# A change to a kernel

A Trainium2 kernel in raw Bass. Each change is traced through the code before it is run; then its result is given, and at the end why.

## The inputs

From the reference program:

~~~python
kernel_name = 'mk_early_fusion_d2_tok_img1024_r4_3ce176'
~~~

The reference program's inputs, by name, type and shape:

~~~text
x: float32 [8, 64, 256, 4]
txt: float32 [8, 32, 256]
L0_tok_Wq_w: float32 [64, 64]
L0_tok_Wq_b: float32 [64]
L0_tok_Wk_w: float32 [64, 64]
L0_tok_Wk_b: float32 [64]
L0_tok_Wv_w: float32 [64, 64]
L0_tok_Wv_b: float32 [64]
L0_tok_w_bias: float32 [256, 256]
L0_tok_out_w: float32 [256, 256]
L0_tok_out_b: float32 [256]
L0_tok_ln_g: float32 [256]
L0_tok_ln_b: float32 [256]
L0_tok_local_mask: bool [256, 256]
L0_attn_W_Q: float32 [512, 256]
L0_attn_W_K: float32 [512, 256]
L0_attn_W_V: float32 [512, 256]
L0_attn_W_g_w: float32 [512, 256]
L0_attn_W_g_b: float32 [512]
L0_attn_W_O: float32 [256, 512]
L0_attn_decay_log: float32 [8]
L0_ffn_weight: float32 [256, 256]
L1_attn_w_qkv: float32 [768, 256]
L1_attn_w_conv1: float32 [256]
L1_ffn_gate_w: float32 [8, 256]
L1_ffn_W1: float32 [8, 384, 256]
L1_ffn_W2: float32 [8, 256, 192]
L1_ffn_Ws1: float32 [768, 256]
L1_ffn_Ws2: float32 [256, 384]
~~~

## The kernel

This version passes the check below. Parts that the changes do not touch are left out, as marked.

~~~python
from contextlib import ExitStack
import concourse.bass as bass
from concourse import mybir
F32 = mybir.dt.float32
F32R = mybir.dt.float32r
BF16 = mybir.dt.bfloat16
U8 = mybir.dt.uint8
U32 = mybir.dt.uint32
ALU = mybir.AluOpType
ACT = mybir.ActivationFunctionType
AX = mybir.AxisListType
P = 128
B, F, L, H0 = 8, 64, 256, 4
TXT = 32
D = 256
T = L + TXT
NT = 3
TP = NT * P
ROWS = (P, P, TXT)
NQ = P // TXT
NI = B * T // P
NGR = NI // NT
HA, DK = 8, 64
QR = P // (HA // 2)
DA = HA * DK
E, HE, HS = 8, 192, 384
# ... lines 27 to 31 left out
FC = D // P
WIDTHS = (T, T - P, 2 * TXT)
SCORE_COLS = sum(WIDTHS)
def ge(eng, sem, value):
    if isinstance(value, int) and value <= 0:
        return
    eng.wait_ge(sem, value)
class Steps:
    def __init__(self, eng, sem, start):
        self.eng, self.sem, self.n = eng, sem, start
    def __call__(self, ins):
        self.n = self.n + 1
        ins.then_inc(self.sem, 1)
# ... lines 45 to 61 left out
def token_mixer(nc, g, ins):
    with ExitStack() as ctx:
        def sb(name, shape, dt=F32):
            return ctx.enter_context(nc.sbuf_tensor(name, shape, dt))
        def sem(name):
            return ctx.enter_context(nc.semaphore(name))
        ps = g["ps"]
        hres = g["hres"]
        ident, gam = g["ident"], g["gam"]
# ... lines 71 to 87 left out
        yt = sb("a_yt", [P, FC, L])
# ... lines 89 to 125 left out
        hi_done = sem("a_hi_done")
# ... lines 127 to 142 left out
        def _(sp):
# ... lines 144 to 156 left out
            sp.dma_start(draw[:], row_broadcast(ins["decay_log"], HA)).then_inc(gam_in, 16)
            for i, n in enumerate("qkv"):
                sp.dma_start(wqkv[0:F, i * F:(i + 1) * F], ins[f"w{n}_t"]).then_inc(w_in, 16)
                sp.dma_start(wqkv[F:F + 1, i * F:(i + 1) * F],
                             ins[f"b{n}"].rearrange("(a n) -> a n", a=1)).then_inc(w_in, 16)
            sp.dma_start(ewt[:], ins["w_bias_t"].rearrange("(s p) t -> p s t", p=P)).then_inc(ew_in, 16)
            sp.dma_start(mask8[:], ins["mask_t"].rearrange("(s p) t -> p s t", p=P)).then_inc(ew_in, 16)
            sp.dma_start(outb[:], row_broadcast(ins["out_b"], D)).then_inc(ln_in, 16)
            sp.dma_start(outw[:], ins["out_w"].rearrange("(c p) n -> p c n", p=P)).then_inc(ln_in, 16)
            sp.dma_start(lng[:], row_broadcast(ins["ln_g"], D)).then_inc(ln_in, 16)
            sp.dma_start(lnb[:], row_broadcast(ins["ln_b"], D)).then_inc(ln_in, 16)
            load_flat(0)
            load_x(1)
            for i, n in enumerate(("W_Q_t", "W_K_t", "W_V_t", "W_g_t")):
                sp.dma_start(stage[:, :, i * DA:(i + 1) * DA],
                             ins[n].rearrange("(c p) n -> p c n", p=P)).then_inc(attw_in, 16)
# ... lines 173 to 178 left out
            sp.dma_start(g["wo"][:], ins["W_O_t"].rearrange("(c p) n -> p c n", p=P)).then_inc(later_in, 16)
            for e in range(E):
                sp.dma_start(g["w1raw"][:, :, e * 2 * HE:(e + 1) * 2 * HE],
                             ins["W1_t"][e].rearrange("(c p) n -> p c n", p=P)).then_inc(later_in, 16)
                sp.dma_start(g["w2"][:, :, e, :],
                             ins["W2_t"][e].rearrange("(c p) n -> p c n", p=HE // 2)).then_inc(later_in, 16)
            sp.dma_start(g["w1raw"][:, :, E * 2 * HE:],
                         ins["Ws1_t"].rearrange("(c p) n -> p c n", p=P)).then_inc(later_in, 16)
            sp.dma_start(g["ws2"][:], ins["Ws2_t"].rearrange("(c p) n -> p c n", p=P)).then_inc(later_in, 16)
# ... lines 188 to 234 left out
            def step(b, s1, s2, s3):
                if s1:
                    qkv_products(b + 2)
                if s3:
                    turn(b)
                if s2:
                    sums(b + 1)
                if s3:
                    project(b)
            skewed(pe, step)
        @block.scalar
        def _(act):
# ... lines 247 to 265 left out
            def copy_yt(b):
                act.wait_ge(turned, b + 1)
                ge(act, out_done, b)
                nc.scalar.copy(yt[:].rearrange("p c l -> p (c l)"), ps[:, 6, :]).then_inc(yt_done, 1)
            def step(b, s1, s2, s3):
                if s3:
                    copy_yt(b)
                if s1:
                    exps(b + 2)
                if s3:
                    if isinstance(b, int) and b == 0:
                        act.wait_ge(attw_in, 16 * 4)
                    nc.scalar.copy(part_of(g["wa_hi"], b), part_of(stage, b)).then_inc(hi_done, 1)
            skewed(act, step)
        @block.vector
        def _(dve):
# ... lines 282 to 284 left out
            step(nc.vector.tensor_scalar(gam[:], gam[:], 1.0, None, ALU.add))
# ... lines 286 to 296 left out
            def divide(b):
                step = Steps(dve, y_steps, b * 2 + 2)
                dve.wait_ge(nd_done, b + 1)
                step(nc.vector.scalar_tensor_tensor(out=den[:], in0=eq[:, b % 2], scalar=1.0,
                                                    in1=ps[:, 4:6, D:2 * D], op0=ALU.add, op1=ALU.mult))
# ... lines 302 to 304 left out
            def norm(b):
# ... lines 306 to 309 left out
                nc.vector.tensor_tensor(hp[:].rearrange("p t f -> p (t f)"), ps[:, 7, :],
                                        xb[:].rearrange("p t f -> p (t f)"), ALU.add).then_inc(hp_done, 1)
                dve.wait_ge(hp_done, b + 1)
                for t in range(2):
                    last = nc.vector.bn_stats(stats[:, t, :], hp[:, t, :])
                step(last)
                nc.vector.memset(tick[:], 0.0)
                for t in range(2):
                    last = nc.vector.bn_aggr(mv[:, t, :], stats[:, t, :])
                step(last)
                nc.vector.tensor_scalar(ve[:], mv[:, :, 1:2], LN_EPS, None, ALU.add).then_inc(var_done, 1)
                dve.wait_ge(rstd_done, b + 1)
                ge(dve, gain_steps, 2 * b)
                for t in range(2):
                    last = nc.vector.tensor_scalar(hn[:, t, :], hp[:, t, :], mv[:, t, 0:1], rstd[:, t, :],
                                                   ALU.subtract, ALU.mult)
                last.then_inc(hn_done, 1)
            def step(b, s1, s2, s3):
                if s1:
                    weigh(b + 2)
                if s2:
                    divide(b + 1)
                if s3:
                    norm(b)
            skewed(dve, step)
        @block.gpsimd
        def _(pool):
# ... lines 337 to 340 left out
            for i in range(2 * B, NI):
                first = (i - 2 * B) * NQ
                pool.dma_start(hres[:, i, :], ins["txt"][first:first + NQ].rearrange("q r f -> (q r) f")
                               ).then_inc(txt_in, 16)
            def add_bias(b):
# ... lines 346 to 349 left out
                nc.gpsimd.tensor_tensor(xb[:], xfl[:], twice(outb), ALU.add).then_inc(xb_done, 1)
# ... lines 351 to 354 left out
            def gain(b):
# ... lines 356 to 358 left out
                nc.gpsimd.tensor_tensor(hres[:, bass.ds(b * 2, 2), :] if not isinstance(b, int) else
                                        hres[:, b * 2:b * 2 + 2, :], hn[:], twice(lnb),
                                        ALU.add).then_inc(gain_steps, 1)
            def split(b):
                pool.wait_ge(hi_done, b + 1)
                nc.gpsimd.tensor_tensor(part_of(g["wa_lo"], b), part_of(stage, b),
                                        part_of(g["wa_hi"], b).bitcast(F32), ALU.subtract)
            add_bias(0)
            nc.gpsimd.memset(g["decay"][:, :, SCORE_COLS - 2 * TXT:SCORE_COLS - TXT], 0.0)
            for h in range(HA):
                pool.wait_ge(decay_set, h + 1)
                nc.gpsimd.affine_select(out=g["decay"][:, h, 0:T], in_=g["decay"][:, h, 0:T],
# ... lines 371 to 373 left out
                nc.gpsimd.tensor_copy(g["decay"][:, h, T:T + P + TXT],
                                      g["decay"][:, h, 0:P + TXT]).then_inc(pool_done, 1)
                nc.gpsimd.tensor_copy(g["decay"][:, h, SCORE_COLS - TXT:SCORE_COLS],
                                      g["decay"][:, h, 0:TXT]).then_inc(pool_done, 1)
# ... lines 378 to 389 left out
def setup(nc, g):
    with ExitStack() as ctx:
# ... lines 392 to 394 left out
        def _(pool):
            nc.gpsimd.memset(g["mhalf"][:], -0.5)
            nc.gpsimd.memset(g["ident"][:], 0.0).then_inc(zeroed, 1)
            pool.wait_ge(zeroed, 1)
            nc.gpsimd.affine_select(out=g["ident"][:], in_=g["ident"][:], compare_op=ALU.not_equal,
                                    fill=1.0, base=0, pattern=[[-1, P]],
                                    channel_multiplier=1).then_inc(g["ident_ready"], 1)
def norm_stats(nc, step, tiles, stats, mv, ve, tick, var_done):
    for t, tile in enumerate(tiles):
        last = nc.vector.bn_stats(stats[:, t, :], tile)
    step(last)
    nc.vector.memset(tick[:], 0.0)
    for t in range(len(tiles)):
        last = nc.vector.bn_aggr(mv[:, t, :], stats[:, t, :])
    step(last)
    nc.vector.tensor_scalar(ve[:, 0:len(tiles)], mv[:, 0:len(tiles), 1:2], LN_EPS, None, ALU.add).then_inc(var_done, 1)
def text_rows(b):
    return slice(TXT * (b % NQ), TXT * (b % NQ) + TXT)
def text_tile(b):
    return 2 * B + b // NQ
def split_products(nc, out, x_hi, x_lo, w_hi, w_lo, start, stop):
    nc.tensor.matmul(out, x_hi, w_hi, start=start, stop=False)
    nc.tensor.matmul(out, x_hi, w_lo, start=False, stop=False)
    return nc.tensor.matmul(out, x_lo, w_hi, start=False, stop=stop)
def linear_attention(nc, g):
    with ExitStack() as ctx:
        def sb(name, shape, dt=F32):
            return ctx.enter_context(nc.sbuf_tensor(name, shape, dt))
        def sem(name):
            return ctx.enter_context(nc.semaphore(name))
        ps, hres, ident = g["ps"], g["hres"], g["ident"]
        wa_hi, wa_lo = g["wa_hi"], g["wa_lo"]
        NP = HA // 2
        NG = 3 * NP // 2
        AW = SCORE_COLS
        stats = sb("b_stats", [P, NT, 6])
        mv = sb("b_mv", [P, NT, 2])
        ve = sb("b_ve", [P, NT, 1])
        rstd = sb("b_rstd", [P, NT, 1])
        tick = sb("b_tick", [P, 1])
# ... lines 435 to 452 stand in the diff
        bg = sb("b_bg", [P, NP])
        pick = sb("b_pick", [P, P])
        spread = sb("b_spread", [P, P])
        bias_in = sem("b_bias_in")
        pick_set = sem("b_pick_set")
        tables_done = sem("b_tables_done")
# ... lines 459 to 463 left out
        hi_done = sem("b_hi_done")
# ... lines 465 to 471 left out
        v_done = sem("b_v_done")
        v_read = sem("b_v_read")
# ... lines 474 to 483 left out
        y_done = sem("b_y_done")
        y_hi_done = sem("b_y_hi_done")
        y_lo_done = sem("b_y_lo_done")
        wo_done = sem("b_wo_done")
# ... lines 488 to 493 stand in the diff
        @block.sync
        def _(sp):
            for j in range(NP):
                sp.dma_start(bg[:, j:j + 1], g["W_g_b"].rearrange("(j p a) -> j p a", p=P, a=1)[j]
# ... lines 498 to 504 stand in the diff
                ge(pe, lo_done, b)
                q = text_rows(b)
# ... lines 507 to 529 stand in the diff
                        pe.wait_ge(phi_done, NP * b + (1, 2, 4)[i - 3])
                    for k in range(2):
                        cols = 2 * i + k
                        cols += 0 if i < NP else NP
                        cols = slice(cols * P, (cols + 1) * P)
                        for fc in range(FC):
                            mm = split_products(nc, ps[:, group(i) + k, 0:T], wa_hi[:, fc, cols],
                                                wa_lo[:, fc, cols], x_hi[:, fc, 0:T], x_lo[:, fc, 0:T],
                                                fc == 0, fc == FC - 1)
                    mm.then_inc(qk_done if i < NP else gate_done, 1)
            def denominators(b):
                pe.wait_ge(gate_read, 2 * (b + 1))
                pe.wait_ge(qz_done, NP * (b + 1))
                for j in range(NP):
                    rows = slice(QR * j, QR * j + QR)
                    mm = nc.tensor.matmul(ps[rows, 5, 0:T], pick[:, rows], z[:, j, :], start=True, stop=True)
                mm.then_inc(den_done, 1)
            def spread_out(b):
                for half in range(2):
                    pe.wait_ge(rd_done, 2 * b + half + 1)
                    cols = slice(half * T // 2, (half + 1) * T // 2)
                    for j in range(NP):
                        rows = slice(QR * j, QR * j + QR)
                        mm = nc.tensor.matmul(ps[:, 2 + j, cols], spread[rows, :], rd[rows, cols],
# ... lines 554 to 556 left out
            def scores(b, j):
                if j == 0:
                    pe.wait_ge(lo_done, b + 1 if b == B - 1 else b + 2)
                elif j == 1:
                    pe.wait_ge(sg_done, 2 * (b + 1))
                else:
                    pe.wait_ge(masked, NP * b + j - 1)
# ... lines 564 to 572 stand in the diff
                mm.then_inc(score_done, 1)
# ... lines 574 to 588 stand in the diff
            def attend(b):
                scores(b, 0)
                scores(b, 1)
                for j in range(NP):
                    values(b, j)
                    if j + 2 < NP:
                        scores(b, j + 2)
            def output(b, t):
# ... lines 597 to 607 stand in the diff
                    attend(b)
                if s2:
                    projections(b + 1)
                if s3:
                    output(b, 0)
                if s2:
                    if b == -1:
                        pe.wait_ge(tables_done, 2)
                    denominators(b + 1)
                if s1:
                    turn_x(b + 2)
                if s3:
# ... lines 620 to 627 stand in the diff
            act.wait_ge(tables_done, 1)
            nc.scalar.copy(spread[:], ps[:, 7, 0:P]).then_inc(tables_done, 1)
# ... lines 630 to 640 stand in the diff
                    nc.scalar.activation(ex[:, i % 2], ps[:, group(i):group(i) + 2, 0:T], ACT.Exp
                                         ).then_inc(exp_done, 1)
                for i in range(NP, NG):
                    act.wait_ge(gate_done, 2 * b + i - NP + 1)
                    if i == NP:
                        ge(act, y_done, NP * b)
                    for k in range(2):
                        j = 2 * (i - NP) + k
                        last = nc.scalar.activation(sg[:, j, :], ps[:, group(i) + k, 0:T], ACT.Sigmoid,
                                                    bias=bg[:, j:j + 1])
                    last.then_inc(gate_read, 1)
# ... lines 652 to 664 stand in the diff
                if s2:
                    evacuate(b + 1)
                if s1:
                    split_x(b + 2)
            unrolled(step, B)
        @block.vector
        def _(dve):
            step = Steps(dve, pick_set, 0)
            for r in range(2):
                rows = slice(r * DK, (r + 1) * DK)
                last = nc.vector.tensor_copy(gpair[rows, :],
                                             g["gam"][rows, :].rearrange("p (j r) -> p j r", r=2)[:, :, r])
# ... lines 677 to 682 stand in the diff
            def norm(b):
                step = Steps(dve, ln_steps, 2 * b)
                tiles = [hres[:, 2 * b + t, :] for t in range(2)]
                if b % NQ == 0:
                    tiles.append(hres[:, text_tile(b), :])
                norm_stats(nc, step, tiles, stats, mv, ve, tick, var_done)
                dve.wait_ge(rstd_done, b + 1)
                ge(dve, x_turned, b)
                for t, tile in enumerate(tiles):
                    last = nc.vector.tensor_scalar(xn[:, t, :] if t < 2 else xn_text[:], tile, mv[:, t, 0:1],
                                                   rstd[:, t, :], ALU.subtract, ALU.mult)
                last.then_inc(xn_done, 1)
# ... lines 695 to 706 stand in the diff
                    ge(dve, num_done, NP * b + j - 1)
                    nc.vector.tensor_tensor(a[:, j % 2], ps[:, bank(j):bank(j) + 2, 0:AW],
                                            g["decay"][:, 2 * j:2 * j + 2, :], ALU.mult).then_inc(masked, 1)
                    if j > 0:
                        take(b, j - 1)
                take(b, NP - 1)
            def phi(b):
                for i in range(NP):
# ... lines 715 to 719 left out
                    nc.vector.scalar_tensor_tensor(out=qk[:, 2 * i:2 * i + 2, 0:T],
                                                   in0=ps[:, group(i):group(i) + 2, 0:T], scalar=0.0,
                                                   in1=ex[:, i % 2], op0=ALU.max,
                                                   op1=ALU.add).then_inc(phi_done, 1)
                dve.wait_ge(phi_done, NP * (b + 1))
                ge(dve, den_done, b)
                for j in range(NP):
                    nc.vector.tensor_tensor_scan(z[:, j, :], gpair[:, j:j + 1].to_broadcast([P, T]),
                                                 qk[:, NP + j, 0:T], 0.0, ALU.mult, ALU.add
                                                 ).then_inc(z_done, 1)
                for j in range(NP // 2, NP):
                    dve.wait_ge(z_done, NP * b + j + 1)
                    nc.vector.tensor_tensor(z[:, j, :], z[:, j, :], qk[:, j, 0:T], ALU.mult
# ... lines 733 to 739 stand in the diff
                dve.wait_ge(den_done, b + 1)
                ge(dve, spread_done, 2 * b)
                step(nc.vector.tensor_scalar(rd[:], ps[:, 5, 0:T], ATT_EPS, None, ALU.add))
                for half in range(2):
                    cols = slice(half * T // 2, (half + 1) * T // 2)
                    nc.vector.reciprocal(rd[:, cols], rd[:, cols]).then_inc(rd_done, 1)
            def divide(b):
                dve.wait_ge(gate_read, 2 * (b + 1))
                for i in range(2):
# ... lines 749 to 761 stand in the diff
                if s1:
                    norm(b + 2)
                if s3:
                    split_y(b)
                if s2:
                    phi(b + 1)
                    invert(b + 1)
# ... lines 769 to 779 stand in the diff
            def step(b, s1, s2, s3):
                if s1:
                    pool.wait_ge(var_done, b + 3)
                    n = NT if (b + 2) % NQ == 0 else 2
                    nc.gpsimd.tensor_tensor(rstd[:, 0:n], ve[:, 0:n],
                                            g["mhalf"][:, 0:n].rearrange("p (t a) -> p t a", a=1),
                                            ALU.pow).then_inc(rstd_done, 1)
                if s2:
                    for j in range(NP // 2):
                        pool.wait_ge(z_done, NP * (b + 1) + j + 1)
                        nc.gpsimd.tensor_tensor(z[:, j, :], z[:, j, :], qk[:, j, 0:T], ALU.mult
                                                ).then_inc(qz_done, 1)
                if b == -1:
                    pool.wait_ge(tables_done, 2)
                    nc.gpsimd.tensor_copy(wo_hi[:], g["wo"][:]).then_inc(tables_done, 1)
                    pool.wait_ge(tables_done, 3)
                    nc.gpsimd.tensor_tensor(wo_lo[:], g["wo"][:], wo_hi[:].bitcast(F32), ALU.subtract
                                            ).then_inc(tables_done, 1)
            unrolled(step, B)
def feed_forward(nc, g, ins):
    with ExitStack() as ctx:
        def sb(name, shape, dt=F32):
            return ctx.enter_context(nc.sbuf_tensor(name, shape, dt))
        def sem(name):
            return ctx.enter_context(nc.semaphore(name))
        ps, hres, ident = g["ps"], g["hres"], g["ident"]
# ... lines 806 to 838 left out
        x_hi = sb("c_x_hi", [P, FC, TP], F32R)
        x_lo = sb("c_x_lo", [P, FC, TP], F32R)
# ... lines 841 to 862 left out
        hi_done = sem("c_hi_done")
# ... lines 864 to 882 left out
        def tiles(k):
# ... lines 884 to 886 left out
        def tiles_of(b):
            return [hres[:, i, :] for i in range(NT * b, NT * b + NT)]
# ... lines 889 to 893 left out
        def _(sp):
            for n, t in (("hadamard", hraw), ("ffn_w", wf), ("Wq1", wq1)):
                sp.dma_start(t[:], ins[n].rearrange("(c p) n -> p c n", p=P)).then_inc(w_in, 16)
            for c in range(FC):
                sp.dma_start(w1c[:, c:c + 1], ins["w_conv1"].rearrange("(c p a) -> c p a", p=P, a=1)[c]
                             ).then_inc(w_in, 16)
            for n, t in (("Wk1_t", g["wk_t"]), ("Wv1", g["wv"]), ("Wv1_t", g["wv_t"]), ("gate_t", g["gate"])):
                sp.dma_start(t[:], ins[n].rearrange("(c p) n -> p c n", p=P)).then_inc(later_in, 16)
            sp.wait_ge(later_in, 16 * 4)
        @block.tensor
        def _(pe):
# ... lines 905 to 918 left out
            def turn_x(b):
                pe.wait_ge(xn_done, b + 1)
                ge(pe, hi_done, b)
                ge(pe, lo_done, b)
                for fc in range(FC):
                    for t in range(NT):
                        mm = nc.tensor.transpose(ps[:, fc, t * P:(t + 1) * P],
                                                 xn[:, t, fc * P:(fc + 1) * P], ident[:])
                mm.then_inc(x_turned, 1)
            def rotate(b):
                pe.wait_ge(hi_done, b + 1)
                pe.wait_ge(lo_done, b + 1)
                ge(pe, q_done, b)
                for t in range(NT):
                    for fc in range(FC):
                        for n, x in enumerate((x_hi, x_lo)):
# ... lines 935 to 959 left out
            def step(b, s1, s2, s3, s4):
                if s2:
                    if b == -2:
                        weights()
                        pe.wait_ge(ternt_ready, 4)
                    rotate(b + 2)
                if s4:
                    agent_sums(b)
                if s2:
                    turn_q(b + 2)
                if s1:
                    turn_x(b + 3)
                if s2:
                    ternary(b + 2)
            skewed4(step, NGR)
        @block.scalar
        def _(act):
            def weights():
# ... lines 978 to 981 left out
                nc.scalar.copy(wrow[:], ps[:, 7, 0:D]).then_inc(rows_read, 1)
                nc.scalar.copy(ub[:], ps[:, 6, 0:D]).then_inc(rows_read, 1)
                act.wait_ge(prep, 1)
            def step(b, s1, s2, s3, s4):
                if b == -2:
                    weights()
                if s2:
                    act.wait_ge(inv_done, b + 3)
                    for t in range(NT):
                        last = nc.scalar.activation(qm[:, t, :], tiles(2)[:, t, :], ACT.Identity,
                                                    bias=roundc[:], scale=xinv[:, t:t + 1])
                    last.then_inc(scaled, 1)
                    act.wait_ge(q_turned, b + 3)
                    ge(act, ff_done, b + 2)
                    nc.scalar.copy(q_t[:], q_turn[:, 0:FC * TP].rearrange("p (c f) -> p c f", c=FC)
                                   ).then_inc(qt_done, 1)
                if s1:
                    act.wait_ge(x_turned, b + 4)
                    ge(act, had_done, b + 3)
                    nc.scalar.copy(x_hi[:], ps[:, 0:2, 0:TP]).then_inc(hi_done, 1)
                if s4:
                    nc.scalar.copy(part_of(g["w1_hi"], b), part_of(g["w1raw"], b)).then_inc(w_rounded, 1)
            skewed4(step, NGR)
        @block.vector
        def _(dve):
            def weights():
# ... lines 1008 to 1015 left out
                for s, f in enumerate((0.5, -0.5)):
                    last = nc.vector.tensor_scalar(wlim[:, :, s], wsc[:], f, None, ALU.mult)
                step(last)
                for c in range(FC):
                    last = nc.vector.tensor_scalar(tneg[:, c, :], wf[:, c, :], wlim[:, c, 1:2], None, ALU.is_lt)
                step(last)
                for c in range(FC):
                    last = nc.vector.scalar_tensor_tensor(out=tern[:, c, :], in0=wf[:, c, :], scalar=wlim[:, c, 0:1],
                                                          in1=tneg[:, c, :], op0=ALU.is_gt, op1=ALU.subtract)
                last.then_inc(tern_ready, 1)
                for c in range(FC):
                    nc.vector.tensor_scalar(diag[:, c, :], ident[:], wsc[:, c:c + 1], None, ALU.mult)
                    last = nc.vector.tensor_scalar(w1b[:, c, :], ones[:], w1c[:, c:c + 1], None, ALU.mult)
                    last.then_inc(pool_prep, 1)
# ... lines 1030 to 1040 left out
            def norm(b):
                dve.wait_ge(rstd_done, b + 1)
                ge(dve, x_turned, b)
                for t in range(NT):
                    last = nc.vector.tensor_scalar(xn[:, t, :], hres[:, NT * b + t, :], mv[:, t, 0:1], rstd[:, t, :],
                                                   ALU.subtract, ALU.mult)
                last.then_inc(xn_done, 1)
            def split_x(b):
                dve.wait_ge(hi_done, b + 1)
                nc.vector.tensor_tensor(x_lo[:], ps[:, 0:2, 0:TP], x_hi[:].bitcast(F32),
                                        ALU.subtract).then_inc(lo_done, 1)
# ... lines 1052 to 1057 left out
            def quantise(b):
# ... lines 1059 to 1061 left out
                nc.vector.tensor_scalar(qi[:], qm[:], ROUND, None, ALU.subtract).then_inc(q_done, 1)
            def add(b):
                dve.wait_ge(ff_done, b + 1)
                for t in range(NT):
                    r = hres[:, NT * b + t, :]
                    last = nc.vector.scalar_tensor_tensor(out=r, in0=tiles(5)[:, t, :], scalar=xsc[:, t:t + 1],
                                                          in1=r, op0=ALU.mult, op1=ALU.add)
                last.then_inc(h2_done, 1)
# ... lines 1070 to 1073 left out
            def agents(b):
                dve.wait_ge(rstd3_done, b + 1)
                for t in range(NT):
                    last = nc.vector.tensor_scalar(x3[:, NT * b + t, :], hres[:, NT * b + t, :], mv3[:, t, 0:1],
                                                   rstd3[:, t, :], ALU.subtract, ALU.mult)
                last.then_inc(x3_done, 1)
                dve.wait_ge(x3_done, b + 1)
                for t in range(NT):
                    i = NT * b + t
                    last = nc.vector.tensor_tensor_reduce(junk[:, t, :], x3[:, i, :], ub[:], 1.0, 0.0,
                                                          ALU.mult, ALU.add, agr[:, i:i + 1])
                last.then_inc(agr_done, 1)
# ... lines 1086 to 1095 left out
            def step(b, s1, s2, s3, s4):
                if b == -2:
                    weights()
                if s2:
                    scale(b + 2)
                if s1:
                    norm_sums(b + 3)
                if s2:
                    quantise(b + 2)
                if s1:
                    norm(b + 3)
                if s3:
                    agent_norm_sums(b + 1)
                if s1:
                    split_x(b + 3)
                if s3:
                    agents(b + 1)
                if s2:
                    add(b + 2)
                if s4:
                    split_w1(b)
            skewed4(step, NGR)
        @block.gpsimd
        def _(pool):
# ... lines 1120 to 1126 left out
            nc.gpsimd.affine_select(out=text, in_=text, compare_op=ALU.is_ge, fill=0.0, base=0,
                                    pattern=[[P, NI - 2 * B], [-TXT, B]], channel_multiplier=1).then_inc(mine_set, 1)
            pool.wait_ge(mine_set, 2)
            nc.gpsimd.affine_select(out=text, in_=text, compare_op=ALU.is_ge, fill=0.0, base=TXT - 1,
                                    pattern=[[-P, NI - 2 * B], [TXT, B]], channel_multiplier=-1).then_inc(mine_set, 1)
            def step(b, s1, s2, s3, s4):
                mh = g["mhalf"][:, 0:NT].rearrange("p (t a) -> p t a", a=1)
                if s1:
                    pool.wait_ge(var_done, b + 4)
                    nc.gpsimd.tensor_tensor(rstd[:], ve[:], mh, ALU.pow).then_inc(rstd_done, 1)
                if s3:
                    pool.wait_ge(var3_done, b + 2)
                    nc.gpsimd.tensor_tensor(rstd3[:], ve3[:], mh, ALU.pow).then_inc(rstd3_done, 1)
            skewed4(step, NGR)
def agent_attention(nc, g):
    with ExitStack() as ctx:
        def sb(name, shape, dt=F32):
            return ctx.enter_context(nc.sbuf_tensor(name, shape, dt))
        def sem(name):
            return ctx.enter_context(nc.semaphore(name))
        ps, hres, ident, x3 = g["ps"], g["hres"], g["ident"], g["x3"]
# ... lines 1148 to 1182 left out
        def _(pool):
# ... lines 1184 to 1189 left out
            nc.gpsimd.affine_select(out=blocks, in_=blocks, compare_op=ALU.not_equal, fill=1.0, base=0,
                                    pattern=[[-1, B], [0, TXT]], channel_multiplier=1).then_inc(sel_ready, 1)
        def spread_of(i):
            bank, half = (i // 4, (i // 2) % 2) if i < 2 * B else (6, i - 2 * B)
# ... lines 1194 to 1265 left out
        def _(dve):
            for q in range(NQ):
                rows = slice(q * TXT, q * TXT + TXT)
                last = nc.vector.tensor_copy(fold[rows, :], ident[rows, rows])
            last.then_inc(text_done, 1)
# ... lines 1271 to 1282 left out
            for i in range(NI):
# ... lines 1284 to 1286 left out
                nc.vector.tensor_tensor_reduce(junk[:, i % 4, :], x3[:, i, :], spread_of(i), 1.0, 0.0,
                                               ALU.mult, ALU.add, score[:, i:i + 1]).then_inc(scored, 1)
# ... lines 1289 to 1292 left out
            nc.vector.tensor_tensor(zero[:], agr[:], agr[:], ALU.subtract).then_inc(scored, 1)
# ... lines 1294 to 1324 left out
        def sb(name, shape, dt=F32):
            return ctx.enter_context(nc.sbuf_tensor(name, shape, dt))
# ... lines 1327 to 1364 left out
def shared_expert(nc, g):
    with ExitStack() as ctx:
        def sb(name, shape, dt=F32):
            return ctx.enter_context(nc.sbuf_tensor(name, shape, dt))
        def sem(name):
            return ctx.enter_context(nc.semaphore(name))
        ps, hres, ident = g["ps"], g["hres"], g["ident"]
# ... lines 1372 to 1379 left out
        x_hi = sb("d_x_hi", [P, FC, TP], F32R)
        x_lo = sb("d_x_lo", [P, FC, TP], F32R)
# ... lines 1382 to 1392 left out
        hi_done = sem("d_hi_done")
# ... lines 1394 to 1403 left out
        def _(sp):
            def store(b):
                sp.wait_ge(xn_done, b + 1)
                rows = g["x_rows"][b * TP:(b + 1) * TP]
                sp.dma_start(rows.rearrange("(t p) f -> p t f", p=P), xn[:]).then_inc(stored, 16)
# ... lines 1409 to 1412 left out
        def _(pe):
# ... lines 1414 to 1422 left out
            def hidden(b, i):
# ... lines 1424 to 1430 left out
                for gate in range(2):
                    col = E * 2 * HE + gate * HS + i * P
# ... lines 1433 to 1443 left out
            def output(b):
                for t in range(NT):
                    if t != 1:
                        ge(pe, z_read, 2 * b - 1 + t // 2)
                    if t == 2:
                        pe.wait_ge(sct_done, b + 1)
                    for i in range(NC):
                        if t == 0:
                            pe.wait_ge(ht_done, NC * b + i + 1)
                        mm = nc.tensor.matmul(ps[:, 6 + t // 2, (t % 2) * D:(t % 2) * D + D],
                                              ht[:, i, t * P:t * P + P], ws2[:, i, :],
                                              start=i == 0, stop=i == NC - 1)
                    if t == 1:
                        mm.then_inc(z_done, 1)
                for t in range(NT):
                    mm = nc.tensor.transpose(ps[:, 7, D + t * E:D + (t + 1) * E], sct[:, t * P:(t + 1) * P],
                                             ident[0:E, 0:E])
                mm.then_inc(z_done, 1)
            def step(b, s1, s2, s3):
                if s3:
                    for i in range(NC):
                        hidden(b, i)
                    scores(b)
                if s2:
                    turn_x(b + 1)
                if s3:
                    output(b)
            unrolled(step, NGR)
        @block.scalar
        def _(act):
            def step(b, s1, s2, s3):
                if s3:
                    for i in range(NC):
                        act.wait_ge(h_done, (NC + 1) * b + i + 1)
                        nc.scalar.activation(si[:, i, :], ps[:, 3 + 2 * (i % 2), 0:TP],
                                             ACT.Silu).then_inc(silu_done, 1)
                if s3:
                    act.wait_ge(h_done, (NC + 1) * (b + 1))
                    nc.scalar.copy(sct[:, 0:TP], ps[0:E, 5, 0:TP]).then_inc(sct_done, 1)
                if s2:
                    act.wait_ge(x_turned, b + 2)
                    nc.scalar.copy(x_hi[:], ps[:, 0:2, 0:TP]).then_inc(hi_done, 1)
            unrolled(step, NGR)
        @block.vector
        def _(dve):
            nc.vector.tensor_copy(g_hi[:], g["gate"][:]).then_inc(g_steps, 1)
            dve.wait_ge(g_steps, 1)
            nc.vector.tensor_tensor(g_lo[:], g["gate"][:], g_hi[:].bitcast(F32), ALU.subtract).then_inc(g_steps, 1)
# ... lines 1492 to 1494 left out
            def norm(b):
# ... lines 1496 to 1498 left out
                for t in range(NT):
                    last = nc.vector.tensor_scalar(xn[:, t, :], hres[:, NT * b + t, :], mv[:, t, 0:1], rstd[:, t, :],
                                                   ALU.subtract, ALU.mult)
                last.then_inc(xn_done, 1)
            def split_x(b):
                dve.wait_ge(hi_done, b + 1)
                nc.vector.tensor_tensor(x_lo[:], ps[:, 0:2, 0:TP], x_hi[:].bitcast(F32),
                                        ALU.subtract).then_inc(lo_done, 1)
# ... lines 1507 to 1511 left out
            def take(b, tiles):
                dve.wait_ge(z_done, 2 * b + 1 + tiles[0] // 2)
                for t in tiles:
                    r = hres[:, NT * b + t, :]
                    add = nc.vector.tensor_tensor(r, ps[:, 6 + t // 2, (t % 2) * D:(t % 2) * D + D],
                                                  r, ALU.add)
                if t == 1:
                    add.then_inc(z_read, 1)
# ... lines 1520 to 1523 left out
            def step(b, s1, s2, s3):
                if s3:
                    gated(b)
                if s2:
                    split_x(b + 1)
                if s1:
                    norm_sums(b + 2)
                if s3:
                    take(b, (0, 1))
                if s1:
                    norm(b + 2)
                if s3:
                    take(b, (2,))
# ... lines 1537 to 1539 left out
            def step(b, s1, s2, s3):
                if s1:
                    pool.wait_ge(var_done, b + 3)
                    nc.gpsimd.tensor_tensor(rstd[:], ve[:], g["mhalf"][:, 0:NT].rearrange("p (t a) -> p t a", a=1),
                                            ALU.pow).then_inc(rstd_done, 1)
            unrolled(step, NGR)
def route(nc, g):
    with ExitStack() as ctx:
        def sb(name, shape, dt=F32):
            return ctx.enter_context(nc.sbuf_tensor(name, shape, dt))
        def sem(name):
            return ctx.enter_context(nc.semaphore(name))
        ps = g["ps"]
# ... lines 1553 to 1592 left out
        PART = 2 * NI // 6
# ... lines 1594 to 1622 left out
        def _(pe):
# ... lines 1624 to 1635 left out
            nc.tensor.transpose(ps[:, 3, 0:2 * NB], found_t[:], g["ident"][0:2 * NB, 0:2 * NB]).then_inc(pe_done, 1)
        @block.vector
        def _(dve):
# ... lines 1639 to 1650 left out
            V.tensor_tensor(both[:], pick[0][:], pick[1][:], ALU.add).then_inc(both_done, 1)
# ... lines 1652 to 1677 left out
            rows = cols[:].rearrange("p (a j) -> p a j", a=1).to_broadcast([P, PART, P])
# ... lines 1679 to 1703 left out
def expert_blocks(nc, g):
    with ExitStack() as ctx:
        def sb(name, shape, dt=F32):
            return ctx.enter_context(nc.sbuf_tensor(name, shape, dt))
        def sem(name):
            return ctx.enter_context(nc.semaphore(name))
        ps, ident = g["ps"], g["ident"]
# ... lines 1711 to 1714 left out
        x_hi = sb("f_x_hi", [P, 2, D], F32R)
        x_lo = sb("f_x_lo", [P, 2, D], F32R)
# ... lines 1717 to 1722 left out
        hi_done = sem("f_hi_done")
# ... lines 1724 to 1733 left out
        def _(pe):
# ... lines 1735 to 1744 left out
            def hidden(j, e):
# ... lines 1746 to 1748 left out
                for fc in range(FC):
                    cols = bass.ds(e * (2 * HE), 2 * HE)
                    rows = slice(fc * P, (fc + 1) * P)
# ... lines 1752 to 1852 left out
def combine(nc, g, out):
    with ExitStack() as ctx:
        hres = g["hres"]
# ... lines 1856 to 1893 left out
def experts(nc, g, out):
    with ExitStack() as ctx:
        def sb(name, shape, dt=F32):
            return ctx.enter_context(nc.sbuf_tensor(name, shape, dt))
# ... lines 1898 to 1902 left out
        g["x_rows"] = nc.dram_tensor("x_rows", (P * NI, D), F32, kind="Internal").ap()
# ... lines 1904 to 1910 left out
        def sb(name, shape, dt=F32):
            return ctx.enter_context(nc.sbuf_tensor(name, shape, dt))
        g = {
            "ps": ctx.enter_context(nc.psum_tensor("ps", [P, 8, 512], F32)),
            "hres": sb("hres", [P, NI, D]),
            "ident": sb("ident", [P, P]),
# ... lines 1917 to 1935 left out
def kernel(**inputs):
# ... lines 1937 to 1966 left out
    ins = {n[3:]: nc.dram_tensor(n, a.shape, mybir.dt.from_np(a.dtype), kind="ExternalInput").ap()
# ... lines 1968 to 1976 left out
~~~

## The check

Each version is built for the chip and then run in the instruction-level simulator with its race detector on. The run must end, and the outputs must be finite and agree with the reference within bounds. A version can fail by a data race, a semaphore race, a deadlock, NaN or inf, wrong values, a read of memory that it has not written, or a refusal by the build. The simulator fills memory that was never written with NaN and refuses most reads of bytes that still belong to an earlier tile. The race detector takes semaphore waits and drains, with what follows from them, as order. Queue order serves between TensorE's matmuls and transposes, except in the row-tile case below; on another engine it does not order a compute instruction's write after an earlier compute instruction's read, whatever the distance. It also counts as data races, when nothing orders them, two engines on one PSUM bank and 32-partition quadrant, reads included; two matmuls from different row tiles of one tiling mode into one bank and quadrant; and two Pool instructions in which different Q7 cores both read or both write the same 16 partitions, the cores being counted from each operand's start partition. A wait on an engine's compute instruction covers its earlier compute instructions. Most reads of SBUF or PSUM bytes last written under another tensor's name are refused, padding included.

## Change 1, to the kernel above

~~~diff
--- before.py
+++ after.py
@@ -435,18 +435,21 @@
         warm = sb("b_warm", [P, 1])
         xn = sb("b_xn", [P, 2, D])
         xn_text = sb("b_xn_text", [P, D])
-        x_hi = sb("b_x_hi", [P, FC, T], F32R)
-        x_lo = sb("b_x_lo", [P, FC, T], F32R)
+        x_hi = sb("b_x_hi", [P, FC, T + P], F32R)
+        x_lo = sb("b_x_lo", [P, FC, T + P], F32R)
         qk = sb("b_qk", [P, 2 * NP, T])
         ex = sb("b_ex", [P, 2, 2, T])
-        v = sb("b_v", [P, NT, DA])
+        v = sb("b_v", [P, 2, DA])
+        v_text = sb("b_v_text", [P, DA])
         sg = sb("b_sg", [P, NP, T])
         z = sb("b_z", [P, NP, T])
         a = sb("b_a", [P, 2, 2, AW])
         rd = sb("b_rd", [P, T])
         yt = sb("b_yt", [P, NP, T])
-        y_hi = sb("b_y_hi", [P, NP, T], F32R)
-        y_lo = sb("b_y_lo", [P, NP, T], F32R)
+        y_hi = sb("b_y_hi", [P, NP, L], F32R)
+        y_lo = sb("b_y_lo", [P, NP, L], F32R)
+        y_hi_text = sb("b_y_hi_text", [P, NP, P], F32R)
+        y_lo_text = sb("b_y_lo_text", [P, NP, P], F32R)
         wo_hi = sb("b_wo_hi", [P, NP, D], F32R)
         wo_lo = sb("b_wo_lo", [P, NP, D], F32R)
         gpair = sb("b_gpair", [P, NP])
@@ -488,6 +491,18 @@
         res_done = sem("b_res_done")
         def group(i):
             return (2, 4, 6, 2, 4, 2)[i]
+        def starts(b):
+            return b % NQ == 0
+        def ends(b):
+            return b % NQ == NQ - 1
+        def v_count(b):
+            return b + (b + NQ - 1) // NQ
+        def wo_count(b):
+            return 2 * b + b // NQ
+        def res_count(b):
+            return b + b // NQ
+        def width(b):
+            return T + P if starts(b) else T
         def bank(j):
             return 4 * (j % 2)
         block = ctx.enter_context(nc.Block())
@@ -498,7 +513,7 @@
                              ).then_inc(bias_in, 16)
         @block.tensor
         def _(pe):
-            pe.wait_ge(pick_set, 3)
+            pe.wait_ge(pick_set, 4)
             nc.tensor.transpose(ps[:, 7, 0:P], pick[:], ident[:]).then_inc(tables_done, 1)
             def turn_x(b):
                 pe.wait_ge(xn_done, b + 1)
@@ -507,23 +522,27 @@
                 for fc in range(FC):
                     for t in range(2):
                         nc.tensor.transpose(ps[:, fc, t * P:(t + 1) * P], xn[:, t, fc * P:(fc + 1) * P], ident[:])
+                    if starts(b):
+                        nc.tensor.transpose(ps[:, fc, T:T + P], xn_text[:, fc * P:(fc + 1) * P], ident[:])
                     mm = nc.tensor.transpose(ps[:, fc, L:T], xn_text[q, fc * P:(fc + 1) * P], ident[q, q])
                 mm.then_inc(x_turned, 1)
             def projections(b):
                 pe.wait_ge(lo_done, b + 1)
                 ge(pe, sg_done, 2 * b)
                 ge(pe, masked, NP * b)
-                for t in range(NT):
+                for t in range(NT if starts(b) else 2):
                     for fc in range(FC):
-                        rows = slice(t * P, t * P + ROWS[t])
+                        rows = slice(t * P, t * P + P) if t < 2 else slice(T, T + P)
                         cols = slice(2 * DA, 3 * DA)
-                        mm = split_products(nc, ps[0:ROWS[t], 2 + t, :], x_hi[:, fc, rows], x_lo[:, fc, rows],
+                        mm = split_products(nc, ps[:, 2 + t, :], x_hi[:, fc, rows], x_lo[:, fc, rows],
                                             wa_hi[:, fc, cols], wa_lo[:, fc, cols], fc == 0, fc == FC - 1)
                     if t:
                         mm.then_inc(v_done, 1)
                 for i in range(NG):
-                    if i < 2:
-                        pe.wait_ge(v_read, 2 * b + i + 1)
+                    if i == 0:
+                        pe.wait_ge(v_read, v_count(b) + 1)
+                    elif i == 1:
+                        pe.wait_ge(v_read, v_count(b + 1))
                     elif i == 2:
                         ge(pe, y_done, NP * b)
                     else:
@@ -564,9 +583,10 @@
                 col = 0
                 for s in range(NT):
                     m, n = ROWS[s], WIDTHS[s]
+                    keys = slice(0, P) if s < 2 else text_rows(b)
                     for r in range(2):
                         rows = slice(DK * r, DK * r + DK)
-                        mm = nc.tensor.matmul(ps[0:m, bank(j) + r, col:col + n],
+                        mm = nc.tensor.matmul(ps[keys, bank(j) + r, col:col + n],
                                               qk[rows, NP + j, s * P:s * P + m],
                                               qk[rows, j, T - n:T], start=True, stop=True)
                     col += n
@@ -574,15 +594,19 @@
             def values(b, j):
                 pe.wait_ge(masked, NP * b + j + 1)
                 ge(pe, y_done, NP * b + j - 1)
-                if j < 2:
-                    ge(pe, res_done, 2 * (b - 1) + j + 1)
+                if j == 0:
+                    ge(pe, res_done, res_count(b - 1) + 1 if b else 0)
+                elif j == 1:
+                    ge(pe, res_done, res_count(b))
                 col = 0
                 for s in range(NT):
-                    n, kk = WIDTHS[s], ROWS[s]
+                    n = WIDTHS[s]
+                    keys = slice(0, P) if s < 2 else text_rows(b)
                     for r in range(2):
                         h = 2 * j + r
                         mm = nc.tensor.matmul(ps[DK * r:DK * r + DK, 6 + j % 2, T - n:T],
-                                              v[0:kk, s, h * DK:(h + 1) * DK], a[0:kk, j % 2, r, col:col + n],
+                                              v[:, s, h * DK:(h + 1) * DK] if s < 2 else
+                                              v_text[keys, h * DK:(h + 1) * DK], a[keys, j % 2, r, col:col + n],
                                               start=s == 0, stop=s == NT - 1)
                     col += n
                 mm.then_inc(num_done, 1)
@@ -597,11 +621,15 @@
                 if b == 0 and t == 0:
                     pe.wait_ge(tables_done, 4)
                 pe.wait_ge(y_lo_done, b + 1)
-                m = ROWS[t]
-                rows = slice(t * P, t * P + m)
+                rows = slice(t * P, t * P + P)
                 for j in range(NP):
-                    mm = split_products(nc, ps[0:m, 6 + t // 2, (t % 2) * D:(t % 2) * D + D], y_hi[:, j, rows],
-                                        y_lo[:, j, rows], wo_hi[:, j, :], wo_lo[:, j, :], j == 0, j == NP - 1)
+                    mm = split_products(nc, ps[:, 6, t * D:t * D + D], y_hi[:, j, rows], y_lo[:, j, rows],
+                                        wo_hi[:, j, :], wo_lo[:, j, :], j == 0, j == NP - 1)
+                mm.then_inc(wo_done, 1)
+            def output_text():
+                for j in range(NP):
+                    mm = split_products(nc, ps[:, 7, 0:D], y_hi_text[:, j, :], y_lo_text[:, j, :],
+                                        wo_hi[:, j, :], wo_lo[:, j, :], j == 0, j == NP - 1)
                 mm.then_inc(wo_done, 1)
             def step(b, s1, s2, s3):
                 if s3:
@@ -620,8 +648,8 @@
                     output(b, 1)
                 if s2:
                     spread_out(b + 1)
-                if s3:
-                    output(b, 2)
+                if s3 and ends(b):
+                    output_text()
             unrolled(step, B)
         @block.scalar
         def _(act):
@@ -630,11 +658,12 @@
             act.wait_ge(bias_in, 16 * NP)
             def evacuate(b):
                 nc.scalar.activation(warm[:], g["gam"][:, 0:1], ACT.Exp)
-                act.wait_ge(v_done, 2 * b + 1)
+                act.wait_ge(v_done, v_count(b) + 1)
                 ge(act, num_done, NP * b)
-                nc.scalar.copy(v[:, 0:2, :], ps[:, 2:4, :]).then_inc(v_read, 1)
-                act.wait_ge(v_done, 2 * b + 2)
-                nc.scalar.copy(v[0:TXT, 2, :], ps[0:TXT, 4, :]).then_inc(v_read, 1)
+                nc.scalar.copy(v[:], ps[:, 2:4, :]).then_inc(v_read, 1)
+                if starts(b):
+                    act.wait_ge(v_done, v_count(b) + 2)
+                    nc.scalar.copy(v_text[:], ps[:, 4, :]).then_inc(v_read, 1)
                 for i in range(NP):
                     act.wait_ge(qk_done, NP * b + i + 1)
                     ge(act, phi_done, NP * b + i - 1)
@@ -652,13 +681,14 @@
             def split_x(b):
                 act.wait_ge(x_turned, b + 1)
                 ge(act, gate_done, 2 * b)
-                nc.scalar.copy(x_hi[:], ps[:, 0:2, 0:T]).then_inc(hi_done, 1)
+                nc.scalar.copy(x_hi[:, :, 0:width(b)], ps[:, 0:2, 0:width(b)]).then_inc(hi_done, 1)
             def round_y(b):
                 for j in range(NP):
                     act.wait_ge(y_done, NP * b + j + 1)
                     if j == 0:
-                        ge(act, wo_done, 3 * b)
-                    nc.scalar.copy(y_hi[:, j, :], yt[:, j, :]).then_inc(y_hi_done, 1)
+                        ge(act, wo_done, wo_count(b))
+                    nc.scalar.copy(y_hi[:, j, :], yt[:, j, 0:L]).then_inc(y_hi_done, 1)
+                nc.scalar.copy(y_hi_text[:, :, text_rows(b)], yt[:, :, L:T]).then_inc(y_hi_done, 1)
             def step(b, s1, s2, s3):
                 if s3:
                     round_y(b)
@@ -677,6 +707,10 @@
             step(last)
             step(nc.vector.memset(pick[:], 0.0))
             nc.vector.memset(ps[:, 0:2, T:], 0.0)
+            for q in range(1, NQ):
+                last = nc.vector.tensor_copy(g["decay"][TXT * q:TXT * q + TXT, :, AW - TXT:AW],
+                                             g["decay"][0:TXT, :, AW - TXT:AW])
+            step(last)
             for r in range(2):
                 last = nc.vector.memset(pick[r * DK:(r + 1) * DK, r:P:QR], 1.0)
             step(last)
@@ -695,12 +729,14 @@
             def take(b, j):
                 dve.wait_ge(num_done, NP * b + j + 1)
                 if j == 0:
-                    ge(dve, y_hi_done, NP * b)
+                    ge(dve, y_hi_done, (NP + 1) * b)
                 nc.vector.tensor_tensor(yt[:, j, :], ps[:, 6 + j % 2, 0:T], sg[:, j, :], ALU.mult
                                         ).then_inc(y_done, 1)
             def split_y(b):
-                dve.wait_ge(y_hi_done, NP * (b + 1))
-                nc.vector.tensor_tensor(y_lo[:], yt[:], y_hi[:].bitcast(F32), ALU.subtract).then_inc(y_lo_done, 1)
+                dve.wait_ge(y_hi_done, (NP + 1) * (b + 1))
+                q = text_rows(b)
+                nc.vector.tensor_tensor(y_lo_text[:, :, q], yt[:, :, L:T], y_hi_text[:, :, q].bitcast(F32), ALU.subtract)
+                nc.vector.tensor_tensor(y_lo[:], yt[:, :, 0:L], y_hi[:].bitcast(F32), ALU.subtract).then_inc(y_lo_done, 1)
             def decay(b):
                 for j in range(NP):
                     dve.wait_ge(score_done, NP * b + j + 1)
@@ -733,7 +769,7 @@
                                             ).then_inc(qz_done, 1)
             def split_x(b):
                 dve.wait_ge(hi_done, b + 1)
-                nc.vector.tensor_tensor(x_lo[:], ps[:, 0:2, 0:T], x_hi[:].bitcast(F32),
+                nc.vector.tensor_tensor(x_lo[:, :, 0:width(b)], ps[:, 0:2, 0:width(b)], x_hi[:, :, 0:width(b)].bitcast(F32),
                                         ALU.subtract).then_inc(lo_done, 1)
             def invert(b):
                 step = Steps(dve, den_steps, b)
@@ -749,13 +785,16 @@
                     dve.wait_ge(spread_done, 2 * b + i + 1)
                     s = sg[:, 2 * i:2 * i + 2, :]
                     nc.vector.tensor_tensor(s, ps[:, 2 + 2 * i:4 + 2 * i, 0:T], s, ALU.mult).then_inc(sg_done, 1)
-            def residual(b, tiles):
-                dve.wait_ge(wo_done, 3 * b + 2 + tiles[0] // 2)
-                for t in tiles:
-                    m = ROWS[t]
-                    r = hres[:, 2 * b + t, :] if t < 2 else hres[text_rows(b), text_tile(b), :]
-                    ins = nc.vector.tensor_tensor(r, ps[0:m, 6 + t // 2, (t % 2) * D:(t % 2) * D + D], r, ALU.add)
+            def residual(b):
+                dve.wait_ge(wo_done, wo_count(b) + 2)
+                for t in range(2):
+                    r = hres[:, 2 * b + t, :]
+                    ins = nc.vector.tensor_tensor(r, ps[:, 6, t * D:t * D + D], r, ALU.add)
                 ins.then_inc(res_done, 1)
+            def residual_text(b):
+                dve.wait_ge(wo_done, wo_count(b + 1))
+                r = hres[:, text_tile(b), :]
+                nc.vector.tensor_tensor(r, ps[:, 7, 0:D], r, ALU.add).then_inc(res_done, 1)
             def step(b, s1, s2, s3):
                 if s3:
                     decay(b)
@@ -769,11 +808,11 @@
                 if s1:
                     split_x(b + 2)
                 if s3:
-                    residual(b, (0, 1))
+                    residual(b)
                 if s2:
                     divide(b + 1)
-                if s3:
-                    residual(b, (2,))
+                if s3 and ends(b):
+                    residual_text(b)
             unrolled(step, B)
         @block.gpsimd
         def _(pool):
~~~

### Trace

1. Hunks in order.
 - Tensors: x_hi/x_lo widen from 288 to 416 columns. v becomes [P,2,512] plus v_text. y_hi/y_lo narrow to 256 columns, plus y_hi_text/y_lo_text.
 - Helpers: starts, ends, v_count, wo_count, res_count, width.
 - PE prologue: pick_set target 3 to 4.
 - turn_x: extra 128-column transpose into banks 0 and 1 at 288:416.
 - projections: text V for four batches into bank 4, only when b%4==0; v_read waits recounted.
 - scores: text keys go to partitions 32q. values: text operands read at 32q; res_done waits recounted.
 - output: two tiles in bank 6. output_text: bank 7, at b=3 and 7.
 - ACT: evacuate, split_x and round_y follow suit.
 - DVE: decay rows replicated, take and split_y recounted, residual split in two.

2. Prologue. The `step` calls on pick_set are gpair 1, zeroed pick 2, decay copies 3, ones 4. PE waits 4, which agrees. The rest of Steps (line 45 on) is left out, so its wait after each increment is unseen; the order of the two pick memsets relies on it as before. Each copy reads decay rows 0:32 and writes 32:64, 64:96 or 96:128, with one input, so the VectorE rule on inputs in two quadrants does not apply.

3. Are the replicated columns enough? AW = 288+160+64 = 512. Text scores occupy 448:512. Columns 448:480 were set to zero on all partitions by the Pool memset. Columns 480:512 hold the 32x32 causal block on rows 0:32, and the copies give each quadrant the same block. Both halves are right for every q.

4. turn_x and the memset. `nc.vector.memset(ps[:, 0:2, T:], 0.0)` also covers 288:416. PE waits xn_done first, and that DVE instruction comes after the memset. Bank room is 416 of 512 columns. xn_text is written by norm(0) and norm(4). norm(4) waits x_turned 4, so batch 3's read has ended. The K=128 and K=32 transposes are of different tiling modes, and the K=32 row tile is one per batch; between batches lo_done orders them.

5. x split. b=0 and 4 copy 416 columns, the others 288. On PE, columns 288:416 are read only by projections t=2, itself under starts(b). ACT waits gate_done 2b before rewriting x_hi. DVE waits hi_done before x_lo and before sharing banks 0 and 1. No stale read follows.

6. v counts. Increments per batch are 2,1,1,1,2,1,1,1. Prefixes are 0,2,3,4,5,7,8,9, and v_count gives 0, 1+1=2, 3, 4, 4+1=5, 5+2=7, and so on. Group 0 (banks 2,3) waits the first copy. Group 1 (banks 4,5) waits v_count(b+1), which at b=0 is 2 and so includes the v_text read of bank 4. At b=1 it is 3, the single copy. V text into bank 4 comes after `masked` NP*b and sg_done 2b, which free banks 4 and 5.

7. Could v_text be overwritten early? evacuate(4) waits num_done 16, so all values of batches 0 to 3 are complete. PE reads the new v_text only after its v_read wait in projections(4).

8. Scores at partitions 32q. K is 64 at row 0 or 64, M is 32, and the output start 0/32/64/96 is a legal column tile. r selects the bank (bank(j)+r), so two row tiles of that mode never meet in one bank. decay multiplies all 128 rows of 448:512, and rows outside the quadrant hold old data. Banks 0 and 1 were zeroed there. Bank 4 has V text on all rows. Bank 5's writer before this block is partly left out, but those rows were already being read by this instruction when text sat on 0:32. The result on those rows is never used by values.

9. values. v_text[keys] and a[keys] both start at 32q, K=32, a legal row tile. The outputs for r=0 and 1 are different quadrants of bank 6+j%2. Could batch b at row tile q meet batch b-1 at q-1 in one bank? The chain num_done, take, y_done, with the PE's y_done waits, completes the earlier one first. The V rows match: text_rows(b) in tile 2B+b//4 are the columns transposed and projected, so partition 32q holds batch b.

10. res_done. Prefixes are b+b//4: 0,1,2,3,5,6,7,8. values(4,0) waits res_count(3)+1 = 4, residual(3), freeing bank 6. values(4,1) waits 5, residual_text(3), freeing bank 7. DVE issues them in that order. At b=0 both are zero.

11. wo_done. Prefixes are 2b+b//4. residual(3) waits 6+2=8. residual_text(3) waits wo_count(4)=9. The text matmul writes only bank 7 while DVE may read bank 6. Was bank 7 free for output_text? projections(b+1) waited all four phi_done, which follow the exp and phi reads of group 6,7; take is covered by y_lo_done.

12. y tensors. ACT increments y_hi_done NP+1=5 times per batch; take waits 5b and split_y 5(b+1). round_y(4) waits wo_done 9, so output_text(3) has finished with y_hi_text before slot 0 is rewritten. split_y(4) inherits that through y_hi_done. The y_lo_text instruction has no increment, but the next DVE instruction's y_lo_done covers it, and PE waits that in output before output_text. The DVE yt read in split_y(b-1) against the write in take(b,0) is ordered through y_lo_done, PE, num_done. All four slots are written before b=3 and b=7 finish.

13. Cycle check at b=3. PE order: attend, projections(4), output 0, denominators, turn_x(5), output 1, spread_out(4), output_text. DVE order: decay, norm(5), split_y, phi, invert, split_x, residual, divide(4), residual_text. invert feeds spread_out before any residual wait, and output_text needs nothing later on DVE. At b=7 only the s3 parts run. No cycle appears.

14. hres text. residual_text(3) adds to tile 16; norm(4), run earlier, reads tile 17. Each text tile is updated once by 128 complete rows.

15. Space: x adds 1024 B, y adds 3072 B, and v is unchanged: 512 B for each of x_hi and x_lo, 1536 B for each y pair, 4096 B per partition in all. The total cannot be formed from the printed lines.

16. Weighing. No fault found. The riskiest new access is ACT's rewrite of y_hi_text at batch 4, closed by `ge(act, wo_done, wo_count(b))`. The remaining doubts are SBUF space and the unseen initial contents of bank 5. The forecast is a pass.

Verdict before the run: it passes the check (chance of passing: 87 in 100).

### Result

The version passed the check. It also gave the right result on a Trainium2 chip.

## Why change 1 passed

A near version failed with a data race:

~~~text
RaceCondition: Single-core race (core 0)
READ(b_pick) without proper synchronization with prior op WRITE(b_pick) which is DVE instruction #118, but this READ is only synchronized with DVE instructions through #117.
Prior Instruction I-2662 : DVE Memset wait:S[b_pick_set]>=3 out=[dt.float32@b_pick_set:[[128, 64], [32, 4]]] mode=Const constant=1065353216 
Current Instruction I-684 :  PE Matmult wait:S[b_pick_set]>=3 out=[dt.float32@ps_set+3584:[[4096, 128], [1, 128]]] in=[dt.float32@ident_set:[[128, 128], [1, 128]], dt.float32@b_pick_set:[[128, 128], [1, 128]]] start_tensor_calc=True stop_tensor_calc=True is_transpose=True tile_size=(128, 128) tile_position=(0, 0)  update:S[b_tables_done]++1
~~~

From that version to this one:

~~~diff
--- before.py
+++ after.py
@@ -514,5 +514,5 @@
         @block.tensor
         def _(pe):
-            pe.wait_ge(pick_set, 3)
+            pe.wait_ge(pick_set, 4)
             nc.tensor.transpose(ps[:, 7, 0:P], pick[:], ident[:]).then_inc(tables_done, 1)
             def turn_x(b):
~~~

The change adds one more increment on `pick_set`. After the gpair copies (1) and `step(nc.vector.memset(pick[:], 0.0))` (2), the new decay copies end in `step(last)`, which makes 3. The memset of ones over `pick[r * DK:(r + 1) * DK, r:P:QR]` now makes 4. PE transposes `pick` right after its wait, so `pe.wait_ge(pick_set, 4)` is the line that keeps this right.

The near version differs only in `pe.wait_ge(pick_set, 3)`. Its message names the pair: I-2662, the DVE Memset with constant 1065353216 (1.0), itself waiting for 3, and I-684, the PE transpose of b_pick, which is also released at 3. At 3 the DVE work is covered only through the decay copies, so the write of ones and the read are unordered. A transpose that ran early could carry missing ones into `spread`, which ACT copies from bank 7. The rule comes from the message and the check: a wait orders only the work up to the increment it counts. Before the change, the ones memset itself made the count 3, so the old constant was right.

The text path holds by recounted waits such as `ge(act, wo_done, wo_count(b))`, which is 9 at batch 4.

The trace in hindsight. The forecast was right. Step 2 decided the place the near version breaks: it counted gpair 1, zeroed pick 2, decay copies 3, ones 4 against the wait for 4. The last step named another access as riskiest, the rewrite of y_hi_text, which is also closed.

Step 15 is false: "512 B for each of x_hi and x_lo" and "4096 B per partition in all". With FC = 2, 128 more columns of 4 bytes are 1024 B each, 2048 B together; with 3072 B for y the growth is 5120 B.

Steps 2 and 8 rested partly on left-out lines: the wait inside Steps and the earlier contents of bank 5. The pass settles both for the simulator, and the space doubt for the build.

To carry over. When a change inserts a counted step before the last increment of a semaphore, recount every wait on that semaphore on other engines. A constant that counts an increment after the inserted step, left as it was, releases the reader one counted step early.
